# A change to a kernel

A Trainium2 kernel in raw Bass. Each change is traced through the code before it is run; then its result is given, and at the end why.

## The inputs

From the reference program:

~~~python
kernel_name = 'mk_cond_seq_d4_seqx_r2_d945b5'
~~~

The reference program's inputs, by name, type and shape:

~~~text
x: float32 [2, 2048, 512]
itok_B_0_15: int32 [2]
itok_B_34_63: int32 [2]
fside_Bx16xSxS_0: float32 [2, 16, 2048, 2048]
condB_theta: float32 [2]
condB_phi: float32 [2]
condB_safetyscore: float32 [2]
mask_Bx1xSxS_bk0: bool [2, 1, 2048, 2048]
L0_cond_down_W: float32 [128, 512]
L0_cond_down_b: float32 [128]
L0_cond_up_W: float32 [512, 128]
L0_cond_up_b: float32 [512]
L0_cond_expert_W: float32 [16, 128, 128]
L0_cond_expert_b: float32 [16, 128]
L0_cond_domain_emb: float32 [16, 128]
L0_cond_ln_gamma: float32 [512]
L0_cond_ln_beta: float32 [512]
L1_cond_W_ada: float32 [512, 1024]
L1_cond_b_ada: float32 [1024]
L1_cond_Wq: float32 [512, 512]
L1_cond_bq: float32 [512]
L1_cond_Wk: float32 [512, 512]
L1_cond_bk: float32 [512]
L1_cond_Wv: float32 [512, 512]
L1_cond_bv: float32 [512]
L1_cond_Wo: float32 [512, 512]
L1_cond_bo: float32 [512]
L1_cond_W1: float32 [512, 2048]
L1_cond_b1: float32 [2048]
L1_cond_W2: float32 [2048, 512]
L1_cond_b2: float32 [512]
L1_cond_g2: float32 [512]
L1_cond_beta2: float32 [512]
L3_cond_U: float32 [512, 32]
L3_cond_V: float32 [512, 32]
L3_cond_safety_bias: float32 [512]
L3_cond_gate_w1: float32 [128, 512]
L3_cond_gate_b1: float32 [128]
L3_cond_gate_w2: float32 [1, 128]
L3_cond_gate_b2: float32 [1]
L3_cond_resp_w: float32 [512, 32]
L3_cond_resp_b: float32 [512]
~~~

## The kernel

This version passes the check below. Parts that the changes do not touch are left out, as marked.

~~~python
import math
from contextlib import ExitStack
import numpy as np
import concourse.bass as bass
from concourse import mybir
F32 = mybir.dt.float32
F32R = mybir.dt.float32r
BF16 = mybir.dt.bfloat16
I32 = mybir.dt.int32
U8 = mybir.dt.uint8
ALU = mybir.AluOpType
ACT = mybir.ActivationFunctionType
AX = mybir.AxisListType
P = 128
D = 512
DC = D // P
HEADS = 16
HD = D // HEADS
FF = 2048
FC = FF // P
ADAPT = 128
EXPERTS = 16
RANK = 32
TOK = 512
TJ = TOK // P
LN_EPS = 1e-5
GS_EPS = 1e-8
MASKED = -1.0e38
MAX_FLOOR = -3.0e37
C_FREQ, C_IOTA, C_IDENT, C_STACK = 0, 2, 2 + EXPERTS, 2 + EXPERTS + P
C_COLS = C_STACK + 2 * HD
TWO_PI_HI, TWO_PI_MID = 6.28125, 0.0019350051879882812
TWO_PI_LO = 2 * math.pi - TWO_PI_HI - TWO_PI_MID
ROUND_MAGIC = 12582912.0
SIN_MAX = 3.1415925
class Parts:
    pass
def after(eng, sem, n):
    if not isinstance(n, int) or n > 0:
        eng.wait_ge(sem, n)
def shape_constants():
    half = D // 2
    freqs = np.exp(np.arange(half, dtype=np.float32) * np.float32(-math.log(10000.0) / (half - 1)))
    out = np.zeros((P, C_COLS), np.float32)
    out[:, C_FREQ:C_FREQ + 2] = freqs.astype(np.float32).reshape(2, P).T
    out[:, C_IOTA:C_IOTA + EXPERTS] = np.arange(EXPERTS, dtype=np.float32)
    out[:, C_IDENT:C_IDENT + P] = np.eye(P, dtype=np.float32)
    out[:, C_STACK:C_STACK + 2 * HD] = np.tile(np.eye(2 * HD, dtype=np.float32), (2, 1))
    return out
def rows(ap, n=P):
    return ap.rearrange("(a n) -> a n", a=1).broadcast_to([n, ap.shape[0]])
class Chain:
    def __init__(self, eng, sem, base):
        self.eng, self.sem, self.base, self.n = eng, sem, base, 0
    def __call__(self, ins):
        self.n += 1
        ins.then_inc(self.sem, 1)
        self.eng.wait_ge(self.sem, self.base + self.n)
    def pipelined(self, ins):
        self.n += 1
        ins.then_inc(self.sem, 1)
        self.eng.wait_ge(self.sem, self.base + self.n - 1)
    def settle(self):
        self.eng.wait_ge(self.sem, self.base + self.n)
def embed_weights(nc, ctx):
    def sb(name, shape, dt=F32):
        return ctx.enter_context(nc.sbuf_tensor(name, shape, dt))
# ... lines 68 to 82 left out
def embed_stage(nc, net, em):
    B, S = net.B, net.S
    NB = S // TOK
    NT = B * NB
    MPR = B * S // P // NT
    GS_STEPS = [2] + [4] * (NT - 3) + [5] * 2
    GS_FIRST = [sum(GS_STEPS[:n]) for n in range(NT + 1)]
    with ExitStack() as ctx:
        def sb(name, shape, dt=F32):
            return ctx.enter_context(nc.sbuf_tensor(name, shape, dt))
        def sem(name):
            return ctx.enter_context(nc.semaphore(name))
# ... lines 95 to 97 left out
        def net_sem(name):
            return net.ctx_stack.enter_context(nc.semaphore(name))
# ... lines 100 to 108 left out
        with ExitStack() as early:
            w_ada = early.enter_context(nc.sbuf_tensor("em_w_ada", [P, DC, 2 * D], F32))
            experts = early.enter_context(nc.sbuf_tensor("em_experts", [P, EXPERTS, P], F32))
# ... lines 112 to 128 left out
        NA = 4 * B + 4 * B
# ... lines 130 to 155 left out
        ps_t = [ctx.enter_context(nc.psum_tensor(f"em_ps_t{i}", [P, 512], F32)) for i in range(2)]
        ps_q = [ctx.enter_context(nc.psum_tensor(f"em_ps_q{i}", [P, 512], F32)) for i in range(3)]
        ps_u = [ctx.enter_context(nc.psum_tensor(f"em_ps_u{i}", [P, 512], F32)) for i in range(2)]
        ps_d = ctx.enter_context(nc.psum_tensor("em_ps_d", [P, 512], F32))
# ... lines 160 to 222 left out
        def batch_of(n):
            return n // NB
        def chunk_x(n, c):
            return c if n == 0 else 4 + 8 * (n - 1) + c
        def chunk_x1(n, c):
            return 8 + 8 * n + c if n < NT - 1 else 4 + 8 * n + c
# ... lines 229 to 269 left out
            def spread_ada_rows():
                sp.wait_ge(s_adrc, 2)
                sp.dma_start(net.ada, ada_rows[:]).then_inc(s_ada_st, 16)
                sp.wait_ge(s_ada_st, 16)
                for b in range(B):
                    sp.dma_start(net.ada_scale[:, b, :], rows(net.ada[b, 0:D])).then_inc(s_ada_in, 16)
                    sp.dma_start(net.ada_shift[:, b, :], rows(net.ada[b, D:2 * D])).then_inc(s_ada_in, 16)
# ... lines 277 to 312 left out
            def to_columns(src, t, c):
                after(pe, s_tev, t - 1)
                for j in range(TJ):
                    last = pe.transpose(ps_t[t % 2][:, j * P:(j + 1) * P], src[:, j, c * P:(c + 1) * P], ident)
                last.then_inc(s_tr, 1)
            def x_columns(n, chunks):
                pe.wait_ge(s_x, 16 * (n + 1))
                for c in chunks:
                    to_columns(x_in, chunk_x(n, c), c)
            def x1_columns(n, chunks):
                pe.wait_ge(s_u, 4 * n + 4)
                for c in chunks:
                    to_columns(rows_of[n % 2], chunk_x1(n, c), c)
# ... lines 326 to 349 left out
            def down_project(n):
                after(pe, s_hid2, n)
                after(pe, s_gst, GS_FIRST[n])
                if n == 0:
                    pe.wait_ge(s_dn, 2 * 16)
                for c in range(DC):
                    pe.wait_ge(s_tev, chunk_x(n, c) + 1)
                    last = pe.matmul(ps_d[:], down[:, c, :], x_t[:, c, :], start=(c == 0), stop=(c == DC - 1))
                last.then_inc(s_down, 1)
            def expert(n):
                pe.wait_ge(s_gelu, n + 1)
                pe.wait_ge(s_expw, batch_of(n) + 1)
                pe.matmul(ps_d[:], net.exp_w[:, batch_of(n), :], hid[:], start=True, stop=True).then_inc(s_exp, 1)
            def up_project(n, parts):
                pe.wait_ge(s_hid2, n + 1)
                if n == 0:
                    pe.wait_ge(s_upw, 4 * 16)
                for j in parts:
                    after(pe, s_res, 4 * n + j - 1)
                    pe.matmul(ps_u[j % 2][:], hid2[:, j * P:(j + 1) * P], up[:], start=True, stop=True).then_inc(s_up, 1)
            def gs_dots(n, k):
                i = GS_FIRST[n] + k
                if k == 0:
                    pe.wait_ge(s_hid2, n + 1)
                pe.wait_ge(s_gsr, i + 1)
                pe.matmul(ps_d[:, 0:2 * (RANK + 1)], ones[:], gs_part[:].rearrange("p m r -> p (m r)"),
                          start=True, stop=True).then_inc(s_dot, 1)
            def ada_matmuls():
                pe.wait_ge(s_wada, 16)
                pe.wait_ge(s_silu, 1)
                for k in range(2):
                    for c in range(DC):
                        last = pe.matmul(ps_q[k][0:B, :], sig[:, c * B:(c + 1) * B], w_ada[:, c, k * D:(k + 1) * D],
                                         start=(c == 0), stop=(c == DC - 1))
                    last.then_inc(s_adt, 1)
            def ada_columns():
                pe.wait_ge(s_adrc, 2)
                for o in range(2 * DC):
                    last = pe.transpose(ps_q[2][:, o * B:(o + 1) * B], ada_rows[:, o * P:(o + 1) * P], ident[0:B, 0:B])
                last.then_inc(s_adr, 1)
# ... lines 390 to 490 left out
            def sines():
                act.wait_ge(s_ang, 1)
                act.activation(sins[:], ang[:], ACT.Sin).then_inc(s_sin, 1)
                act.wait_ge(s_sin, 1)
                act.activation(sig[:], sins[:, 0:4 * B], ACT.Sigmoid).then_inc(s_sig, 1)
            def take_x(n, chunks):
                for c in chunks:
                    t = chunk_x(n, c)
                    act.wait_ge(s_tr, t + 1)
                    act.activation(x_t[:, c, :], ps_t[t % 2][:], ACT.Copy).then_inc(s_tev, 1)
            def take_x1(n, chunks):
                b = batch_of(n)
                act.wait_ge(s_adc, 1)
                for c in chunks:
                    t = chunk_x1(n, c)
                    act.wait_ge(s_tr, t + 1)
                    o = 2 * DC * b + c
                    act.activation(x1_t[n % 2][:, c, :], ps_t[t % 2][:], ACT.Identity, bias=ada_col[:, o + DC:o + DC + 1],
                                   scale=ada_col[:, o:o + 1]).then_inc(s_tev, 1)
            def take_qk(p, i):
                k, c = divmod(i, 4)
                g = 12 * p + i
                act.wait_ge(s_qk, 8 * p + i + 1)
                if p == 0 and i == 0:
                    act.wait_ge(s_qw, 3 * 16)
                after(act, s_split, 8 * p + i - 1)
                act.activation(qk32[:, i % 2, :], ps_q[g % 3][:], ACT.Identity,
                               bias=bqk[:, k, c:c + 1]).then_inc(s_qk32, 1)
            def unit_rows(n):
                act.wait_ge(s_nmr, n + 1)
                res = rows_of[n % 2]
                for j in range(TJ):
                    act.activation(res[:, j, :], res[:, j, :], ACT.Identity, bias=nmr[:, j:j + 1],
                                   scale=rstd[:, 1, j:j + 1]).then_inc(s_u, 1)
            def mask(p, j):
                w = MPR * p + j
                act.wait_ge(s_mk_in, 16 * (p + 1))
                after(act, s_mk_st[w % 2], 16 * (w // 2))
                act.activation(mask_out[:, w % 2, :], mask_in[:, j, :], ACT.Copy, scale=MASKED).then_inc(s_mk, 1)
# ... lines 530 to 566 left out
            def gs_norms(n, k):
                i = GS_FIRST[n] + k
                pool.wait_ge(s_n2, i + 1)
                glink = Chain(pool, s_gpool, i)
                glink(pool.tensor_tensor(gs_norm[:, 2:4], gs_norm[:, 0:2], half_of[:], ALU.pow))
                pool.tensor_tensor(gs_norm[:, 2:4], gs_norm[:, 2:4], gs_eps[:], ALU.add).then_inc(s_nrm, 1)
            def root(n, half):
                link = Chain(pool, s_plink, 4 + 2 * n + half)
                pool.wait_ge(s_mv, 2 * n + half + 1)
                link(pool.tensor_tensor(rstd[:, half, :], mv[:, half, :, 1], eps[:], ALU.add))
                pool.tensor_tensor(rstd[:, half, :], rstd[:, half, :], minus_half[:], ALU.pow).then_inc(s_rs, 1)
# ... lines 578 to 595 left out
            def gs_products(src, step):
                step(v.tensor_tensor(gs_prod[:], src[:], src[:, :, :, 0:1].broadcast_to([P, 2, DC, RANK + 1]), ALU.mult))
                v.tensor_reduce(gs_part[:], gs_prod[:].rearrange("p m c r -> p m r c"), AX.X, ALU.add).then_inc(s_gsr, 1)
            dots = ps_d[:, 0:2 * (RANK + 1)].rearrange("p (m r) -> p m r", m=2)
            def gs_squares(n, k):
                dve.wait_ge(s_dot, GS_FIRST[n] + k + 1)
                v.tensor_copy(gs_norm[:, 0:2].unsqueeze(2), dots[:, :, 0:1]).then_inc(s_n2, 1)
# ... lines 603 to 618 left out
            def split(p, i):
                k, c = divmod(i, 4)
                slink = Chain(dve, s_split_link, 8 * p + i)
                dve.wait_ge(s_qk32, 8 * p + i + 1)
                if c == 0:
                    after(dve, s_qk_st[k], 32 * p)
                frm = qk32[:, i % 2, :]
                factor = unscale if k == 0 else 1.0
                slink(v.tensor_scalar(qk_hi[:, k, c, :], frm, factor, None, ALU.mult))
                v.scalar_tensor_tensor(qk_lo[:, k, c, :], frm, factor, qk_hi[:, k, c, :].bitcast(F32),
                                       ALU.mult, ALU.subtract).then_inc(s_split, 1)
            def residual(n, j):
                dve.wait_ge(s_up, 4 * n + j + 1)
                if j == 0:
                    dve.wait_ge(s_xup, 4 * n + 4)
                    if n >= 2:
                        dve.wait_ge(s_tr, chunk_x1(n - 2, DC - 1) + 1)
                        dve.wait_ge(s_u_st[n % 2], 16 * (n // 2))
                v.tensor_tensor(rows_of[n % 2][:, j, :], ps_u[j % 2][:], x_up[:, j, :], ALU.add).then_inc(s_res, 1)
            def add_up_bias(n, parts):
                for j in parts:
                    dve.wait_ge(s_x, 16 * (n + 1))
                    v.tensor_tensor(x_up[:, j, :], x_in[:, j, :], up_b[:], ALU.add).then_inc(s_xup, 1)
            def row_stats(n, half, j):
                dve.wait_ge(s_res if half == 0 else s_x0, 4 * n + j + 1)
                return v.bn_stats(stats[:, j, :], rows_of[n % 2][:, j, :])
            def moments(n, half, last):
                link = Chain(dve, s_link, 2 * n + half)
                link(last)
                v.memset(wait_cell[:], 0.0)
                for j in range(TJ):
                    last = v.bn_aggr(mv[:, half, j, :], stats[:, j, :])
                last.then_inc(s_mv, 1)
            def centred(n, j):
                if j == 0:
                    dve.wait_ge(s_mv, 2 * n + 1)
                v.scalar_tensor_tensor(rows_of[n % 2][:, j, :], rows_of[n % 2][:, j, :], mv[:, 0, j, 0:1], gamma[:], ALU.subtract,
                                       ALU.mult).then_inc(s_cen, 1)
            def affine(n, j):
                if j == 0:
                    dve.wait_ge(s_rs, 2 * n + 1)
                dve.wait_ge(s_cen, 4 * n + j + 1)
                v.scalar_tensor_tensor(rows_of[n % 2][:, j, :], rows_of[n % 2][:, j, :], rstd[:, 0, j:j + 1], beta[:], ALU.mult,
                                       ALU.add).then_inc(s_x0, 1)
            def minus_mean(n):
                dve.wait_ge(s_rs, 2 * n + 2)
                v.scalar_tensor_tensor(nmr[:], mv[:, 1, :, 0], -1.0, rstd[:, 1, :], ALU.mult, ALU.mult).then_inc(s_nmr, 1)
            def take_v(p, j):
                g = 12 * p + 8 + j
                dve.wait_ge(s_v, 4 * p + j + 1)
                if j == 0:
                    after(dve, s_v_st, 16 * p)
                if p == 0 and j == 0:
                    dve.wait_ge(s_vw, 2 * 16)
                v.tensor_tensor(v_out[:, :, j, :], ps_q[g % 3][:].rearrange("p (h d) -> p h d", d=HD),
                                bv[:].rearrange("p (h d) -> p h d", d=HD), ALU.add).then_inc(s_v_out, 1)
# ... lines 675 to 677 left out
            def take_end(k):
                dve.wait_ge(s_end, k + 1)
                v.tensor_copy(*ends[k]).then_inc(s_end_out, 1)
# ... lines 681 to 727 left out
            def silu():
                dve.wait_ge(s_sig, 1)
                v.tensor_tensor(sig[:], sig[:], sins[:, 0:4 * B], ALU.mult).then_inc(s_silu, 1)
            def take_ada_rows():
                dve.wait_ge(s_bada, 16)
                for k in range(2):
                    part = slice(k * D, (k + 1) * D)
                    dve.wait_ge(s_adt, k + 1)
                    v.tensor_tensor(ada_rows[:, part], ps_q[k][0:B, :], b_ada[:, part], ALU.add).then_inc(s_adrb, 1)
                dve.wait_ge(s_adrb, 1)
                v.tensor_scalar(ada_rows[:, 0:D], ada_rows[:, 0:D], 1.0, None, ALU.add).then_inc(s_adrc, 1)
                dve.wait_ge(s_adrb, 2)
                v.nop().then_inc(s_adrc, 1)
            def take_ada_columns():
                dve.wait_ge(s_adr, 1)
                v.tensor_copy(ada_col[:].rearrange("p (b k c) -> p k c b", b=B, k=2),
                              ps_q[2][:, 0:2 * DC * B].rearrange("p (k c b) -> p k c b", k=2, c=DC)).then_inc(s_adc, 1)
            def rotation_rows():
                for b in range(B):
                    for k in range(2):
                        st = sins[:, 4 * B + 2 * k * B + b:4 * B + 2 * k * B + b + 1]
                        ct = sins[:, 5 * B + 2 * k * B + b:5 * B + 2 * k * B + b + 1]
                        cv = net.rot_c[:, b, :].rearrange("p (n f) -> p n f", f=4)
                        sv = net.rot_s[:, b, :].rearrange("p (n f) -> p n f", f=4)
                        for q in range(2):
                            v.tensor_copy(cv[:, :, 2 * k + q], ct.to_broadcast([P, P]))
                        v.tensor_copy(sv[:, :, 2 * k], st.to_broadcast([P, P]))
                        v.tensor_scalar(sv[:, :, 2 * k + 1], st.to_broadcast([P, P]), -1.0, None, ALU.mult)
# ... lines 756 to 877 left out
def attention_buffers(nc, net, ctx, place):
    S = net.S
    RING = 8
    SPAN = RING * P
    def sb(name, shape, dt=F32):
        return place.enter_context(nc.sbuf_tensor(name, shape, dt))
    def sem(name):
        return ctx.enter_context(nc.semaphore(name))
# ... lines 886 to 889 left out
    def kqv(i):
        at.k_st[i] = sb(f"at_k_stack{i}", [P, S], F32R)
        at.q_st[i] = sb(f"at_q_stack{i}", [P, SPAN], F32R)
        at.v_sb[i] = sb(f"at_v{i}", [P, S // P, HD])
# ... lines 894 to 912 left out
    B, QH = net.B, S // SPAN
# ... lines 914 to 918 left out
    def read_bias(sp, s, b, h, t):
        sp.dma_start(at.tiles[s][:], bias_v[b, h, t]).then_inc(at.s_bias[s], 16)
    def read_kq(sp, i, b, h, q):
        for part in range(4):
            rows_of = slice(part, P, 4)
            sp.dma_start(at.k_st[i][rows_of].bitcast(F32), kv[part // 2][h, b]).then_inc(at.s_kin[i], 16)
            sp.dma_start(at.q_st[i][rows_of].bitcast(F32), qv[part % 2][h, b, q]).then_inc(at.s_qin[i], 16)
    def read_v(sp, i, b, h):
        to = at.v_sb[i][:].rearrange("p (t j) d -> p t (j d)", j=TJ)
        sp.dma_start(to, vv[b, h]).then_inc(at.s_vin[i], 16)
    def read_mask(sp, s, w):
        sp.dma_start(at.negm[s][:], mask_v[w]).then_inc(at.s_nm[s], 16)
    at.read_bias, at.read_kq, at.read_v, at.read_mask = read_bias, read_kq, read_v, read_mask
    return at
def attention_stage(nc, net):
    B, S = net.B, net.S
    QB = S // P
    RING = 8
    PCOLS = S - 256
    HALF = S // 2
    SPAN = RING * P
    QH = S // SPAN
    NH = B * QH * HEADS
    NU = NH * RING
    NP = NU // 2
    KT = S // P
    CH = S // 512
    QUART = KT // 2
    TB = 3
    def place(u):
        n, s = divmod(u, RING)
        bq, h = divmod(n, HEADS)
        b, qh = divmod(bq, QH)
        return n, s, b, qh, h
    with ExitStack() as ctx:
        def sb(name, shape, dt=F32):
            return ctx.enter_context(nc.sbuf_tensor(name, shape, dt))
        def sem(name):
            return ctx.enter_context(nc.semaphore(name))
        tiles, k_st, q_st, v_sb, negm, p_t = net.at.tiles, net.at.k_st, net.at.q_st, net.at.v_sb, net.at.negm, net.at.p_t
        cx_sb, cx_all, rmin, rsum, rinv = net.at.cx_sb, net.at.cx_all, net.at.rmin, net.at.rsum, net.at.rinv
        ps_s = ctx.enter_context(nc.psum_tensor("at_ps_s", [P, S], F32))
        ps_p = [ctx.enter_context(nc.psum_tensor(f"at_ps_p{i}", [P, 512], F32)) for i in range(TB)]
        ps_c = ctx.enter_context(nc.psum_tensor("at_ps_c", [P, 512], F32))
        s_bias, s_nm, s_kin, s_qin = net.at.s_bias, net.at.s_nm, net.at.s_kin, net.at.s_qin
        s_vin, s_pool = net.at.s_vin, net.at.s_pool
        s_qk = sem("at_qk_done")
        s_sc = sem("at_scores_ready")
        s_exp = sem("at_exp_ready")
        s_pt = [sem(f"at_probs_transposed{i}") for i in range(TB)]
        s_pe = [sem(f"at_probs_t_ready{i}") for i in range(TB)]
        s_pv = sem("at_pv_done")
        s_cxs = sem("at_ctx_parts_ready")
        s_cxm = sem("at_ctx_summed")
        s_cxo = sem("at_ctx_ready")
        s_rv = sem("at_rinv_ready")
        s_st = [sem(f"at_ctx_stored{i}") for i in range(RING // 2)]
        def bank(u, c):
            x = u * CH + c
            return x % TB, x // TB
        block = ctx.enter_context(nc.Block())
        @block.sync
        def _(sp):
            at = net.at
            def load_bias(u):
                n, s, b, qh, h = place(u)
                if u >= RING:
                    for c in range(CH):
                        k, i = bank(u - RING, c)
                        if c >= CH - TB:
                            sp.wait_ge(s_pt[k], i + 1)
                at.read_bias(sp, s, b, h, qh * RING + s)
            def load_kq(n):
                _, _, b, qh, h = place(n * RING)
                i = n % 2
                after(sp, s_qk, 2 * RING * (n - 1))
                at.read_kq(sp, i, b, h, qh)
            def load_v(n):
                _, _, b, qh, h = place(n * RING)
                after(sp, s_pv, 4 * (n - 1))
                at.read_v(sp, n % 2, b, h)
            def load_mask(w):
                if w >= RING:
                    v = (w // RING * HEADS - 1) * RING + w % RING
                    sp.wait_ge(s_pool, v + 1)
                    sp.wait_ge(s_qk, 2 * v + 2)
                at.read_mask(sp, w % RING, w)
            def load_ffn():
                for i in range(2):
                    sp.wait_ge(s_st[i], 16)
                    sp.wait_ge(s_st[i + 2], 16)
                sp.dma_start(net.cx[:], net.ctx.rearrange("(t j p) d -> t p j d", j=TJ, p=P)[0]).then_inc(net.s_cx, 16)
                sp.dma_start(net.res[:], net.unit.rearrange("(t j p) d -> t p j d", j=TJ, p=P)[0]).then_inc(net.s_x1, 16)
                sp.dma_start(net.b1[:], net.given["b1"]).then_inc(net.s_ffw, 16)
                for to, a in ((net.g2, "g2"), (net.beta2, "beta2")):
                    for c in range(DC):
                        part = net.given[a][c * P:(c + 1) * P].rearrange("(p a) -> p a", a=1)
                        sp.dma_start(to[:, c:c + 1], part).then_inc(net.s_ffw, 16)
                sp.wait_ge(s_qk, 2 * RING * (NH - 1))
                sp.dma_start(net.wo[:], net.given["Wo"].rearrange("(c p) n -> p c n", p=P)).then_inc(net.s_ffw, 16)
                for to, a in ((net.bo, "bo"), (net.b2, "b2")):
                    sp.dma_start(to[:], rows(net.given[a])).then_inc(net.s_ffw, 16)
            for u in range(at.early, RING):
                load_bias(u)
                load_mask(u)
            for stored, count in at.embed_stores:
                sp.wait_ge(stored, count)
            for n in range(NH):
                for s in range(RING):
                    ahead, si, _, _, hi = place(n * RING + s + 2)
                    if hi == HEADS - 1 and ahead + 1 < NH:
                        load_mask((ahead // HEADS + 1) * RING + si)
                    if n + 1 < NH:
                        load_bias((n + 1) * RING + s)
                        if s == 0:
                            load_kq(n + 1)
                        if s == 2:
                            load_v(n + 1)
            load_ffn()
        @block.gpsimd
        def _(pool):
            for u in range(net.at.early, NU):
                n, s, b, qh, h = place(u)
                pool.wait_ge(s_bias[s], 16 * (n + 1))
                if h == 0:
                    pool.wait_ge(s_nm[s], 16 * (n // HEADS + 1))
                pool.tensor_tensor(tiles[s][:, 0:PCOLS], tiles[s][:, 0:PCOLS], negm[s][:, 0:PCOLS],
                                   ALU.add).then_inc(s_pool, 1)
        @block.tensor
        def _(pe):
            ident = net.consts[:, C_IDENT:C_IDENT + P]
            stack = net.consts[:, C_STACK:C_STACK + 2 * HD]
            def qk(u, a):
                n, s, b, qh, h = place(u)
                if s == 0 and a == 0:
                    pe.wait_ge(s_kin[n % 2], 64 * (n // 2 + 1))
                    pe.wait_ge(s_qin[n % 2], 64 * (n // 2 + 1))
                after(pe, s_sc, 2 * (u - 1) + a + 1)
                for c in range(a * CH // 2, (a + 1) * CH // 2):
                    out = ps_s[:, c * 512:(c + 1) * 512]
                    masked = (c + 1) * 512 > PCOLS
                    last = pe.matmul(out, q_st[n % 2][:, s * P:(s + 1) * P], k_st[n % 2][:, c * 512:(c + 1) * 512],
                                     start=True, stop=not masked)
                    if masked:
                        lo = max(PCOLS, c * 512)
                        if h == 0:
                            pe.wait_ge(s_nm[s], 16 * (n // HEADS + 1))
                        last = pe.matmul(ps_s[:, lo:(c + 1) * 512], net.ident_bf[:], negm[s][:, lo:(c + 1) * 512],
                                         start=False, stop=True)
                last.then_inc(s_qk, 1)
            def transposes(u, chunks):
                s = u % RING
                for c in chunks:
                    if c == 0:
                        pe.wait_ge(s_exp, u + 1)
                    k, i = bank(u, c)
                    after(pe, s_pe[k], i)
                    for y in range(4):
                        t = 4 * c + y
                        last = pe.transpose(ps_p[k][:, y * P:(y + 1) * P], tiles[s][:, t * P:(t + 1) * P], ident)
                    last.then_inc(s_pt[k], 1)
            def pv(pr):
                n = pr * 2 // RING
                after(pe, s_cxo, pr)
                if pr % 4 == 0:
                    pe.wait_ge(s_vin[n % 2], 16 * (n // 2 + 1))
                for u in (2 * pr, 2 * pr + 1):
                    for c in range(CH):
                        k, i = bank(u, c)
                        pe.wait_ge(s_pe[k], i + 1)
                for i in range(QUART):
                    for g in range(4):
                        half, j = divmod(g, 2)
                        t = half * QUART + i
                        last = pe.matmul(ps_c[g * HD:(g + 1) * HD, 0:P], v_sb[n % 2][:, t, :], p_t[pr % 2][:, j, t, :],
                                         start=(i == 0), stop=(i == QUART - 1))
                last.then_inc(s_pv, 1)
            def parts_sum(pr):
                pe.wait_ge(s_cxs, pr + 1)
                pe.matmul(ps_c[:, P:P + 2 * HD], cx_sb[:], stack, start=True, stop=True).then_inc(s_cxm, 1)
            for u in range(2):
                qk(u, 0)
                qk(u, 1)
            for p in range(NP + 2):
                u = 2 * p
                if u + 2 < NU:
                    qk(u + 2, 0)
                    qk(u + 2, 1)
                if p >= 2:
                    parts_sum(p - 2)
                if p < NP:
                    transposes(u, (0, 1))
                    if u + 3 < NU:
                        qk(u + 3, 0)
                    transposes(u, (2, 3))
                    transposes(u + 1, (0,))
                    if u + 3 < NU:
                        qk(u + 3, 1)
                    transposes(u + 1, (1, 2, 3))
                if 1 <= p <= NP:
                    pv(p - 1)
        @block.scalar
        def _(act):
            cxv = net.ctx.rearrange("(b q t p) c -> (b q) p t c", p=P, t=RING, q=QH)
            def exp(u):
                s = u % RING
                act.wait_ge(s_sc, 2 * u + 2)
                act.activation(tiles[s][:, :], tiles[s][:, :], ACT.Exp, bias=rmin[:, s, 1:2], scale=-1.0,
                               accum_out=rsum[:, s:s + 1]).then_inc(s_exp, 1)
            def take(u, c):
                k, i = bank(u, c)
                pr, j = divmod(u, 2)
                after(act, s_pv, pr - 1)
                act.wait_ge(s_pt[k], i + 1)
                act.activation(p_t[pr % 2][:, j, 4 * c:4 * c + 4, :].rearrange("p t q -> p (t q)"), ps_p[k][:],
                               ACT.Copy).then_inc(s_pe[k], 1)
            def store(pr):
                if (pr // 4) % HEADS == HEADS - 1:
                    act.wait_ge(s_cxo, pr + 1)
                    of = slice(2 * (pr % 4), 2 * (pr % 4) + 2)
                    act.dma_start(cxv[pr // (4 * HEADS)][:, of, :], cx_all[:, of, :]).then_inc(s_st[pr % 4], 16)
            exp(0)
            for p in range(NP + 3):
                u = 2 * p
                if 1 <= p <= NP:
                    take(u - 1, 1)
                if p < NP:
                    exp(u + 1)
                    for c in range(3):
                        take(u, c)
                    if u + 2 < NU:
                        exp(u + 2)
                    take(u + 1, 2)
                    take(u + 1, 3)
                if p >= 3:
                    store(p - 3)
            for i in range(RING // 2):
                act.wait_ge(s_st[i], 16 * B * QH)
        @block.vector
        def _(dve):
            v = nc.vector
            def scores(u, a):
                s = u % RING
                if a == 0:
                    dve.wait_ge(s_pool, u + 1)
                else:
                    dve.wait_ge(s_sc, 2 * u + 1)
                dve.wait_ge(s_qk, 2 * u + a + 1)
                half = tiles[s][:, a * HALF:(a + 1) * HALF]
                v.tensor_tensor_reduce(out=half, in0=ps_s[:, a * HALF:(a + 1) * HALF], in1=half, scale=-1.0,
                                       scalar=-MAX_FLOOR if a == 0 else rmin[:, s, 0:1], op0=ALU.add, op1=ALU.min,
                                       accum_out=rmin[:, s, a:a + 1]).then_inc(s_sc, 1)
            def take(u, c):
                k, i = bank(u, c)
                pr, j = divmod(u, 2)
                after(dve, s_pv, pr - 1)
                dve.wait_ge(s_pt[k], i + 1)
                v.tensor_copy(p_t[pr % 2][:, j, 4 * c:4 * c + 4, :].rearrange("p t q -> p (t q)"),
                              ps_p[k][:]).then_inc(s_pe[k], 1)
            def context(pr):
                n, s, b, qh, h = place(2 * pr)
                dve.wait_ge(s_cxm, pr + 1)
                v.reciprocal(rinv[:], rsum[:, s:s + 2]).then_inc(s_rv, 1)
                after(dve, s_st[s // 2], 16 * (n // HEADS))
                dve.wait_ge(s_rv, pr + 1)
                v.tensor_tensor(cx_all[:, s:s + 2, h * HD:(h + 1) * HD],
                                ps_c[:, P:P + 2 * HD].rearrange("p (j d) -> p j d", j=2),
                                rinv[:].unsqueeze(2).broadcast_to([P, 2, HD]), ALU.mult).then_inc(s_cxo, 1)
            def parts(pr):
                dve.wait_ge(s_pv, pr + 1)
                v.tensor_copy(cx_sb[:], ps_c[:, 0:P]).then_inc(s_cxs, 1)
            for u in range(2):
                scores(u, 0)
                scores(u, 1)
            scores(2, 0)
            for p in range(NP + 2):
                u = 2 * p
                if u + 2 < NU:
                    scores(u + 2, 1)
                if p >= 2:
                    context(p - 2)
                if p < NP:
                    take(u, 3)
                    take(u + 1, 0)
                if u + 3 < NU:
                    scores(u + 3, 0)
                    scores(u + 3, 1)
                if 1 <= p <= NP:
                    parts(p - 1)
                if u + 4 < NU:
                    scores(u + 4, 0)
def ffn_stage(nc, net):
    B, S = net.B, net.S
    NB = S // TOK
    NT = B * NB
    GH = D // 4
    with ExitStack() as ctx:
        def sb(name, shape, dt=F32):
            return ctx.enter_context(nc.sbuf_tensor(name, shape, dt))
        def sem(name):
            return ctx.enter_context(nc.semaphore(name))
        cx, res, b1, g2, beta2 = net.cx, net.res, net.b1, net.g2, net.beta2
        wo, bo, b2 = net.wo, net.bo[:], net.b2[:]
        w1 = sb("ff_w1", [P, DC, FF])
        w2 = sb("ff_w2", [P, FC, D])
        minus_half = sb("ff_minus_half", [P, 1])
        eps = sb("ff_eps", [P, 1])
        t2 = sb("ff_cols", [P, DC, TOK])
        hn = sb("ff_norm", [P, TJ, D])
        hn_t = sb("ff_norm_t", [P, DC, TOK])
        hid = sb("ff_hid", [P, FC, TOK])
        x2 = sb("ff_x2", [P, TJ, D])
        x3 = sb("ff_x3", [P, TJ, D])
        swap = sb("ff_swap", [P, D])
        stats = sb("ff_stats", [P, TJ, 6])
        mv = sb("ff_mv", [P, TJ, 2])
        wait_cell = sb("ff_wait_cell", [P, 1])
        rstd = sb("ff_rstd", [P, TJ])
        y = sb("ff_y", [P, TJ, D])
        resp = sb("ff_resp", [P, D])
        resp_bias = sb("ff_resp_bias", [2 * RANK, D], F32R)
        gw1 = sb("ff_gate_w1", [P, DC, GH])
        gb1 = sb("ff_gate_b1", [P, 1])
        gw2 = sb("ff_gate_w2", [P, 1])
        gb2 = sb("ff_gate_b2", [P, 1])
        safe = sb("ff_safety", [P, B])
        ones = sb("ff_ones", [P, P])
        share = sb("ff_share", [2 * RANK, P], F32R)
        feats = sb("ff_feats", [P, NT, P])
        col_sums = sb("ff_col_sums", [P, NT, DC])
        pooled = sb("ff_pooled", [P, DC])
        h1 = sb("ff_gate_hidden", [P, 1])
        act_in = sb("ff_gate_out", [P, 1])
        mod = sb("ff_mod", [P, B])
        strength = sb("ff_strength", [P, B])
        ps_t = [ctx.enter_context(nc.psum_tensor(f"ff_ps_t{i}", [P, 512], F32)) for i in range(4)]
        ps_m = [ctx.enter_context(nc.psum_tensor(f"ff_ps_m{i}", [P, 512], F32)) for i in range(4)]
        s_cx, s_x1, s_w = net.s_cx, net.s_x1, net.s_ffw
        s_w1_in = sem("ff_w1_in")
        s_w2_in = sem("ff_w2_in")
        s_gw = sem("ff_gate_weights_in")
        s_rw = sem("ff_resp_in")
        s_sbo = sem("ff_shift_bias_ready")
        s_rb = sem("ff_resp_bias_ready")
        s_ct = sem("ff_ctx_transposed")
        s_ct_out = sem("ff_ctx_t_ready")
        s_wo = sem("ff_wo_done")
        s_x1m = sem("ff_x1_scaled")
        s_x1b = sem("ff_x1_bias_ready")
        s_res = sem("ff_res_ready")
        s_mv = sem("ff_moments")
        s_rs = sem("ff_rstd_ready")
        s_hn = sem("ff_norm_ready")
        s_x2 = sem("ff_x2_ready")
        s_ht = sem("ff_norm_transposed")
        s_ht_out = sem("ff_norm_t_ready")
        s_w1 = sem("ff_w1_done")
        s_gelu = sem("ff_gelu_ready")
        s_w2 = sem("ff_w2_done")
        s_x2w = sem("ff_w2_taken")
        s_x3 = sem("ff_x3_ready")
        s_xt = sem("ff_x3_transposed")
        s_xt_out = sem("ff_x3_t_ready")
        s_f = sem("ff_feats_done")
        s_f_out = sem("ff_feats_ready")
        s_link = sem("ff_dve_norm_steps")
        s_rot = sem("ff_dve_rotation_steps")
        s_glink = sem("ff_dve_gate_steps")
        s_plink = sem("ff_pool_steps")
        s_x3_st = sem("ff_x3_stored")
        s_y_in = sem("ff_y_in")
        s_back = [sem(f"ff_x3_back{i}") for i in range(NB - 1)]
        s_pl = sem("ff_pooled_ready")
        s_g1 = sem("ff_gate_hidden_done")
        s_hr = sem("ff_gate_hidden_ready")
        s_g2 = sem("ff_gate_done")
        s_sig = sem("ff_sigmoids_ready")
        s_str = sem("ff_strength_ready")
        s_r = sem("ff_response_done")
        s_y = sem("ff_sum_ready")
        s_out = sem("ff_out_stored")
        s_last = sem("ff_last_out_stored")
        LAST = NT - 1
        GATE0 = NB + 1
        turn = [2, 3, 1, 0]
        def out_tile(n):
            return n - GATE0 if GATE0 <= n < GATE0 + NB else None
        def kept(t, j):
            if t < NB:
                return y[:, j, :]
            if t == LAST:
                return x3[:, j, :]
            return w1[:, t - NB, j * D:(j + 1) * D]
        def order(t):
            return turn if t == NB + 1 or t == LAST else range(TJ)
        block = ctx.enter_context(nc.Block())
        @block.sync
        def _(sp):
            cxv = net.ctx.rearrange("(t j p) d -> t p j d", j=TJ, p=P)
            uv = net.unit.rearrange("(t j p) d -> t p j d", j=TJ, p=P)
            x3v = net.x3.rearrange("(t j p) d -> t p j d", j=TJ, p=P)
            ov = net.out.rearrange("b (t j p) d -> (b t) p j d", j=TJ, p=P)
            sp.dma_start(w1[:], net.given["W1"].rearrange("(c p) n -> p c n", p=P)).then_inc(s_w1_in, 16)
            sp.dma_start(w2[:], net.given["W2"].rearrange("(c p) n -> p c n", p=P)).then_inc(s_w2_in, 16)
            for g in range(4):
                sp.dma_start(resp[g * RANK:(g + 1) * RANK, :], net.given["resp_wT"]).then_inc(s_rw, 16)
            sp.dma_start(y[0:2 * RANK, 0, :], rows(net.given["resp_b"], 2 * RANK)).then_inc(s_rw, 16)
            sp.dma_start(y[0:2 * RANK, 1, :], rows(net.given["safety_bias"], 2 * RANK)).then_inc(s_rw, 16)
            sp.dma_start(gw1[:], net.given["gate_w1T"].rearrange("(c p) j -> p c j", p=P)).then_inc(s_gw, 16)
            sp.dma_start(gb1[:], net.given["gate_b1"].rearrange("(p a) -> p a", a=1)).then_inc(s_gw, 16)
            sp.dma_start(gw2[:], net.given["gate_w2"].rearrange("a p -> p a")).then_inc(s_gw, 16)
            sp.dma_start(gb2[:], rows(net.given["gate_b2"])).then_inc(s_gw, 16)
            sp.dma_start(safe[:], rows(net.given["safety"])).then_inc(s_gw, 16)
            for n in range(NT + 1):
                p, o = n - 1, out_tile(n)
                if 1 <= n < NT:
                    sp.wait_ge(s_x2, 4 * p + 4)
                    sp.wait_ge(s_hn, 4 * p + 4)
                    sp.dma_start(res[:], uv[n]).then_inc(s_x1, 16)
                if o is not None:
                    sp.wait_ge(s_x3_st, 16 * (o + 1))
                    if o == 0:
                        sp.wait_ge(s_rb, 1)
                    else:
                        sp.wait_ge(s_out, 16 * o)
                    sp.dma_start(y[:], x3v[o]).then_inc(s_y_in, 16)
                if n + 1 < NT:
                    sp.wait_ge(s_ct, 4 * n + 4)
                    sp.dma_start(cx[:], cxv[n + 1]).then_inc(s_cx, 16)
                if n == NT:
                    sp.wait_ge(s_w1, FC * NT)
                    sp.wait_ge(s_x3_st, 16 * LAST)
                    for i in range(NB - 1):
                        sp.dma_start(w1[:, i, :].rearrange("p (j d) -> p j d", j=TJ), x3v[NB + i]).then_inc(s_back[i], 16)
                if o is not None:
                    sp.wait_ge(s_y, 4 * o + 4)
                    sp.dma_start(ov[o], y[:]).then_inc(s_out, 16)
                if 1 <= n < NT:
                    sp.wait_ge(s_x3, 4 * p + 4)
                    sp.dma_start(x3v[p], x3[:]).then_inc(s_x3_st, 16)
            for i in range(NB - 1):
                t = NB + i
                sp.wait_ge(s_y, 4 * t + 4)
                sp.dma_start(ov[t], w1[:, i, :].rearrange("p (j d) -> p j d", j=TJ)).then_inc(s_last, 16)
            for k, j in enumerate(order(LAST)):
                sp.wait_ge(s_y, 4 * LAST + k + 1)
                sp.dma_start(ov[LAST][:, j, :], x3[:, j, :]).then_inc(s_last, 16)
            sp.wait_ge(s_out, 16 * NB)
            sp.wait_ge(s_last, 16 * (NB - 1 + TJ))
        @block.tensor
        def _(pe):
            ident = net.consts[:, C_IDENT:C_IDENT + P]
            pe.wait_ge(s_w, 16 * net.n_ffw)
            def to_columns(src, c, done):
                for j in range(TJ):
                    last = pe.transpose(ps_t[c][:, j * P:(j + 1) * P], src[:, j, c * P:(c + 1) * P], ident)
                last.then_inc(done, 1)
            def w1_groups(n, first, end):
                p = n - 1
                for f in range(first, end):
                    if f >= 12 or 4 <= f < 8:
                        pe.wait_ge(s_gelu, FC * p + f - 3)
                    elif f >= 8:
                        if n < NT:
                            pe.wait_ge(s_res, 4 * n + f - 8 + 1)
                        else:
                            pe.wait_ge(s_gelu, FC * p + f - 3)
                            if f == 8:
                                pe.wait_ge(s_f_out, n - 1)
                    elif n >= 2:
                        pe.wait_ge(s_x2w, 4 * (p - 1) + f + 1)
                    for k in range(DC):
                        if f == 0:
                            pe.wait_ge(s_ht_out, 4 * p + k + 1)
                        last = pe.matmul(ps_m[f % 4][:], w1[:, k, f * P:(f + 1) * P], hn_t[:, k, :],
                                         start=(k == 0), stop=(k == DC - 1))
                    last.then_inc(s_w1, 1)
            def project_feats(z, bank):
                for c in range(DC):
                    pe.wait_ge(s_xt_out, 4 * z + c + 1)
                    for j in range(TJ):
                        last = pe.matmul(bank[j * RANK:(j + 1) * RANK, 0:P], net.basis[:, c, :],
                                         t2[:, c, j * P:(j + 1) * P], start=(c == 0), stop=(c == DC - 1))
                last.then_inc(s_f, 1)
            def gate_hidden(b):
                pe.wait_ge(s_pl, b + 1)
                for c in range(DC):
                    last = pe.matmul(ps_t[0][:, 0:1], gw1[:, c, :], pooled[:, c:c + 1], start=(c == 0), stop=(c == DC - 1))
                last.then_inc(s_g1, 1)
            def gate_out(b):
                pe.wait_ge(s_hr, b + 1)
                pe.matmul(ps_t[0][:, 1:2], ones[:], h1[:], start=True, stop=True).then_inc(s_g2, 1)
            def response(t, banks, free):
                if t == 0:
                    pe.wait_ge(s_rb, 1)
                for j in order(t):
                    free(j)
                    pe.matmul(banks[j][:], share[:], resp_bias[:], start=True, stop=False)
                for j in order(t):
                    pe.matmul(banks[j][:], feats[j * RANK:(j + 1) * RANK, t, :], resp[j * RANK:(j + 1) * RANK, :],
                              start=False, stop=True).then_inc(s_r, 1)
# ... lines 1420 to 1491 left out
            def after_gate(j):
                if j == 1:
                    pe.wait_ge(s_f_out, NT)
                if j == 0:
                    pe.wait_ge(s_sig, 2)
# ... lines 1497 to 1502 left out
            def gelus(p, first, end):
                for f in range(first, end):
                    act.wait_ge(s_w1, FC * p + f + 1)
                    if p >= 1 and f == 0:
                        act.wait_ge(s_w2, 4 * p)
                    act.activation(hid[:, f, :], ps_m[f % 4][:], ACT.Gelu_apprx_sigmoid,
                                   bias=b1[:, f:f + 1]).then_inc(s_gelu, 1)
            def take_x3(z):
                for c in range(DC):
                    act.wait_ge(s_xt, 4 * z + c + 1)
                    if c == 0:
                        act.wait_ge(s_wo, 4 * min(z + 2, NT))
                        after(act, s_f, z)
                    act.activation(t2[:, c, :], ps_t[c][:], ACT.Identity,
                                   accum_out=col_sums[:, z, c:c + 1]).then_inc(s_xt_out, 1)
            def take_feats(z, bank):
                act.wait_ge(s_f, z + 1)
                act.activation(feats[:, z, :], bank[:, 0:P], ACT.Copy).then_inc(s_f_out, 1)
            def modulate(b):
                if b == 0:
                    act.wait_ge(s_gw, 5 * 16)
                act.activation(mod[:, b:b + 1], safe[:, b:b + 1], ACT.Sigmoid)
            def gate(b):
                act.wait_ge(s_g2, b + 1)
                act.activation(act_in[:], ps_t[0][:, 1:2], ACT.Sigmoid, bias=gb2[:, 0:1]).then_inc(s_sig, 1)
# ... lines 1528 to 1590 left out
            def prepare():
                glink(v.memset(ones[:], 1.0))
                glink(v.tensor_scalar(share[:], ones[0:2 * RANK, :], 1.0 / RANK, None, ALU.mult))
                dve.wait_ge(s_rw, 6 * 16)
                glink(v.tensor_tensor(y[0:2 * RANK, 0, :], y[0:2 * RANK, 0, :], y[0:2 * RANK, 1, :], ALU.add))
                glink(v.tensor_copy(resp_bias[:], y[0:2 * RANK, 0, :]))
                low = slice(RANK, 2 * RANK)
                v.tensor_tensor(resp_bias[low, :], y[low, 0, :], resp_bias[low, :].bitcast(F32),
                                ALU.subtract).then_inc(s_rb, 1)
            def residual(n, j):
                dve.wait_ge(s_x1b, 4 * n + j + 1)
                dve.wait_ge(s_wo, 4 * n + j + 1)
                v.tensor_tensor(res[:, j, :], ps_m[j][:], res[:, j, :], ALU.add).then_inc(s_res, 1)
            def moments(n, j):
                link = Chain(dve, s_link, 4 * n + j)
                dve.wait_ge(s_res, 4 * n + j + 1)
                link(v.bn_stats(stats[:, j, :], res[:, j, :]))
                v.memset(wait_cell[:], 0.0)
                v.bn_aggr(mv[:, j, :], stats[:, j, :]).then_inc(s_mv, 1)
            def normalize(n, j):
                dve.wait_ge(s_rs, 4 * n + j + 1)
                if j == 0:
                    after(dve, s_ht, 4 * n)
                v.tensor_scalar(hn[:, j, :], res[:, j, :], mv[:, j, 0:1], rstd[:, j:j + 1],
                                ALU.subtract, ALU.mult).then_inc(s_hn, 1)
# ... lines 1616 to 1631 left out
            def pool_columns(b):
                dve.wait_ge(s_xt_out, 4 * NB * (b + 1))
                v.tensor_reduce(pooled[:], col_sums[:, b * NB:(b + 1) * NB, :].rearrange("p t c -> p c t"), AX.X,
                                ALU.add).then_inc(s_pl, 1)
            def gate(b):
                dve.wait_ge(s_g1, b + 1)
                if b == 0:
                    dve.wait_ge(s_gw, 5 * 16)
                glink(v.tensor_scalar(h1[:], ps_t[0][:, 0:1], 1.0 / S, gb1[:, 0:1], ALU.mult, ALU.add))
                v.tensor_scalar(h1[:], h1[:], 0.0, gw2[:, 0:1], ALU.max, ALU.mult).then_inc(s_hr, 1)
            def scale_gate(b):
                dve.wait_ge(s_sig, b + 1)
                v.tensor_tensor(strength[:, b:b + 1], act_in[:], mod[:, b:b + 1], ALU.mult).then_inc(s_str, 1)
            def finish(t, banks):
                b = t // NB
                if t < NB:
                    dve.wait_ge(s_y_in, 16 * (t + 1))
                elif t < LAST:
                    dve.wait_ge(s_back[t - NB], 16)
                dve.wait_ge(s_str, b + 1)
                for k, j in enumerate(order(t)):
                    dve.wait_ge(s_r, 4 * t + k + 1)
                    v.scalar_tensor_tensor(kept(t, j), banks[j][:], strength[:, b:b + 1], kept(t, j), ALU.mult,
                                           ALU.add).then_inc(s_y, 1)
# ... lines 1656 to 1680 left out
def build_program(nc, t, out):
    B, S = t["x"].shape[0], t["x"].shape[1]
    def scratch(name, shape, dt=F32):
        return nc.dram_tensor(name, shape, dt, kind="Internal").ap()
    with ExitStack() as ctx:
        def sb(name, shape, dt=F32):
            return ctx.enter_context(nc.sbuf_tensor(name, shape, dt))
# ... lines 1688 to 1712 left out
        with ExitStack() as place:
            net.at = attention_buffers(nc, net, ctx, place)
            net.b1 = place.enter_context(nc.sbuf_tensor("ff_b1", [P, FC], F32))
            net.g2 = place.enter_context(nc.sbuf_tensor("ff_g2_columns", [P, DC], F32))
            net.beta2 = place.enter_context(nc.sbuf_tensor("ff_beta2_columns", [P, DC], F32))
            net.cx = place.enter_context(nc.sbuf_tensor("ff_ctx", [P, TJ, D], F32))
            net.res = place.enter_context(nc.sbuf_tensor("ff_res", [P, TJ, D], F32))
# ... lines 1720 to 1725 left out
        net.s_cx = ctx.enter_context(nc.semaphore("ff_ctx_in"))
        net.s_x1 = ctx.enter_context(nc.semaphore("ff_x1_in"))
        net.s_ffw = ctx.enter_context(nc.semaphore("ff_weights_in"))
# ... lines 1729 to 1733 left out
    def flip(m):
        return np.ascontiguousarray(m.T)
    def columns(v):
        return flip(v.reshape(-1, P))
# ... lines 1738 to 1757 left out
def kernel(**inputs):
    from concourse import bacc
    from concourse.bass_utils import run_bass_kernel_spmd
    nc = bacc.Bacc("TRN2", target_bir_lowering=False, num_devices=1)
    arrays = layout(inputs)
    t = {name: nc.dram_tensor(f"in_{name}", a.shape, mybir.dt.from_np(a.dtype), kind="ExternalInput").ap()
         for name, a in arrays.items()}
    shape = arrays["x"].shape
    out = nc.dram_tensor("out_0", shape, F32, kind="ExternalOutput").ap()
    build_program(nc, t, out)
    r = run_bass_kernel_spmd(nc, [{f"in_{name}": a for name, a in arrays.items()}], core_ids=[0])
    return r.results[0]["out_0"]
~~~

## The check

Each version is built for the chip and then run in the instruction-level simulator with its race detector on. The run must end, and the outputs must be finite and agree with the reference within bounds. A version can fail by a data race, a semaphore race, a deadlock, NaN or inf, wrong values, a read of memory that it has not written, or a refusal by the build. The simulator fills memory that was never written with NaN and refuses most reads of bytes that still belong to an earlier tile.

## Change 1, to the kernel above

~~~diff
--- before.py
+++ after.py
@@ -1141,6 +1141,8 @@
             for p in range(NP + 3):
                 u = 2 * p
                 if 1 <= p <= NP:
+                    if p % 2 == 0:
+                        take(u - 1, 0)
                     take(u - 1, 1)
                 if p < NP:
                     exp(u + 1)
@@ -1199,7 +1201,8 @@
                     context(p - 2)
                 if p < NP:
                     take(u, 3)
-                    take(u + 1, 0)
+                    if p % 2 == 0:
+                        take(u + 1, 0)
                 if u + 3 < NU:
                     scores(u + 3, 0)
                     scores(u + 3, 1)
~~~

### Trace

1. The diff, hunk by hunk.
 - Hunk 1, scalar queue of `attention_stage`: for even `p` from 2 to `NP`, `take(u - 1, 0)` is added in front of `take(u - 1, 1)`. It reads a bank of `ps_p`, writes `p_t[pr % 2][:, 1, 0:4, :]`, waits `s_pv` and `s_pt[k]`, and increments `s_pe[k]`.
 - Hunk 2, vector queue: `take(u + 1, 0)` now runs only for even `p`. It had the same buffers and semaphores.

2. Is every chunk 0 of an odd unit still taken exactly once? The vector engine takes unit 2p+1 for p = 0, 2, 4 and so on, giving units 1, 5, 9. The scalar engine at p = 2 has u = 4 and takes unit 3; at p = 4 it takes unit 7. `NP = NU // 2` with `NU = NH * RING`, so NP = 4·NH is even, and at p = NP the scalar engine takes unit 2·NP-1, the last one. Coverage is complete, with no double take.

3. Is the new scalar operation legal? It is the existing `act.activation(... ps_p[k][:], ACT.Copy)`, with a 512-column fp32 PSUM source and an SBUF destination. The Trainium skill's PSUM page lets ScalarE read PSUM. The form is already used for chunks 0 to 3 by this queue, and no new name appears.

4. Bank numbers. The calls use chunks 0 to 3, so the tensor loop covers a unit with CH = 4. `bank(u, c)` gives x = 4u + c, bank x % 3, use x // 3. For pair p = 1:
 - unit 2: x = 8, 9, 10, 11 on banks 2, 0, 1, 2, uses 2, 3, 3, 3;
 - unit 3: x = 12, 13, 14, 15 on banks 0, 1, 2, 0, uses 4, 4, 4, 5.
 Chunks 0 and 3 of one unit share a bank: x = 12 and x = 15 are both on bank 0.

5. First trip, p = 0, where the diff changes nothing. The vector engine takes x = 3 and x = 4. The scalar engine takes x = 0, 1, 2, then 6 and 7; x = 5 waits for its p = 1. Transposing x = 7 (bank 1, use 2) needs `s_pe[1]` at 2, from x = 1 and x = 4. Both come from takes that do not follow x = 7 on their queues. This trip runs.

6. Trip p = 1 on the tensor queue. `after(pe, s_pe[k], i)` asks for the take three chunks back.
 - x = 8 needs x = 5, the scalar engine's first take at p = 1.
 - x = 9 and x = 10 need x = 6 and x = 7, taken at scalar p = 0.
 - x = 11 and x = 12 need x = 8 and x = 9, from scalar `take(2, 0)` and `take(2, 1)`.
 - x = 13 needs x = 10, from `take(2, 2)`; x = 14 needs x = 11, from vector `take(2, 3)`.
 - x = 15 waits for `s_pe[0]` at 5. Uses 0 to 4 of bank 0 are x = 0, 3, 6, 9, 12, so the take of x = 12, `take(3, 0)`, is required.

7. Who supplies `take(3, 0)` now? The vector queue skips it at p = 1, since 1 % 2 is not 0. The scalar queue has it at the head of p = 2. In front of that, at scalar p = 1, stand `take(u + 1, 2)` and `take(u + 1, 3)`, that is x = 14 and x = 15. The latter does `act.wait_ge(s_pt[k], i + 1)` with k = 0, i = 5, so it waits for `s_pt[0]` at 6. That sixth increment is `last.then_inc(s_pt[k], 1)` on the transposes of x = 15.

8. The cycle: the tensor queue holds x = 15 until `s_pe[0]` is 5; the fifth increment comes from scalar `take(3, 0)`; that lies behind scalar `take(3, 3)`, which waits for x = 15 to be transposed. Could another increment reach bank 0 first? The next bank-0 chunk is x = 18 (unit 4, chunk 2), transposed by PE only after x = 15. `s_pe[0]` stays at 4 and `s_pt[0]` at 5.

9. Does the vector queue get out or race earlier? At p = 1 it runs `take(2, 3)`, then `scores(5, 0)` and `scores(5, 1)`. PE issues both `qk(5, ...)` halves before `transposes(u + 1, (1, 2, 3))`, so these can finish. Then it does `parts(0)`, whose `pv(0)` PE would issue only after x = 15, and it stalls on `s_pv`. The skipped copy removes a wait on `s_pt[0]`, but `scores(5, ...)` keeps its own waits on `s_pool`, `s_qk` and `s_sc`, and touches tile 5 and `ps_s`, not bank 0 of `ps_p`.

10. Is the shared increment of `s_pe[k]` a semaphore race before the stall? Per bank, each take waits for its own transposes, and those wait for the previous take, so increments follow one at a time whichever engine makes them.

11. Parts of `attention_buffers` and `build_program` are left out; the cycle uses only printed waits. Coverage and operands close. The circular wait at unit 3, chunk 3 holds on every schedule and comes before the first moved take can execute. The forecast is a deadlock in the attention stage at p = 1.

Verdict before the run: it deadlocks (chance of passing: 2 in 100).

### Result

The version deadlocked.

~~~text
DeadlockException: Deadlock detected!
simulate(): machine quiescent with 31 timeline(s) still parked — deadlock:
  core 0 I-33291: parked on SemWait { wait: SyncWait { sync_type: semaphore, id: 195, ant_name: Some("at_probs_transposed0"), wait_mode: sem_ge_imm, wait_value: Some(6), wait_reg: None }, receive_overhead_ns: 8 }
  core 0 I-3871: parked on SemWait { wait: SyncWait { sync_type: semaphore, id: 195, ant_name: Some("at_probs_transposed0"), wait_mode: sem_ge_imm, wait_value: Some(6), wait_reg: None }, receive_overhead_ns: 0 }
  core 0 I-39344: parked on SemWait { wait: SyncWait { sync_type: semaphore, id: 201, ant_name: Some("at_pv_done"), wait_mode: sem_ge_imm, wait_value: Some(1), wait_reg: None }, receive_overhead_ns: 7 }
  core 0 I-6669: parked on SemWait { wait: SyncWait { sync_type: semaphore, id: 103, ant_name: Some("at_bias_in3"), wait_mode: sem_ge_imm, wait_value: Some(32), wait_reg: None }, receive_overhead_ns: 35 }
[cut]
~~~

## Trying a fix

Steps 6 to 8 found this fault. `at_probs_transposed0` at 6 is what scalar `take(3, 3)` and sync `load_bias(11)` wait for; `at_pv_done` at 1 is vector `parts(0)`, and `at_bias_in3` at 32 is the pool's unit 11. The list is cut and omits the tensor wait. The repair must put scalar `take(3, 0)` before `take(3, 3)`.

~~~diff
--- before.py
+++ after.py
@@ -1142,6 +1142,4 @@
                 u = 2 * p
                 if 1 <= p <= NP:
-                    if p % 2 == 0:
-                        take(u - 1, 0)
                     take(u - 1, 1)
                 if p < NP:
@@ -1151,4 +1149,6 @@
                     if u + 2 < NU:
                         exp(u + 2)
+                    if p % 2 == 1:
+                        take(u + 1, 0)
                     take(u + 1, 2)
                     take(u + 1, 3)
~~~

At odd `p` the scalar queue now takes chunk 0 of unit u+1 before chunks 2 and 3. Its transposes need only `take(u, 1)`, already made, so the circle opens. Even `p` stays with the vector engine, and `NP - 1` is odd, so the last unit is covered once. Each bank's takes still alternate with its transposes, which keeps `s_pe` and `p_t` ordered. The remaining risk is a wait that the vector queue no longer makes; its other waits appear sufficient. Chance of passing: 93 in 100.

The patched version passed the check.

The run confirms that the circle is open and that the race detector finds nothing in this order; the patched version was not run on a chip. The patch cures the fault and keeps the whole split between engines. It gives up the delay of the moved copy into the next trip. The forecast's "need only `take(u, 1)`" is too narrow: the chunks of unit u+1 also wait for `exp(u + 1)`, and the tensor queue first issues `transposes(u, (2, 3))`, whose chunk 3 needs `take(u, 0)`. Both stand earlier on the scalar queue.

## Why change 1 failed

The code's waits decide it: a copy that frees a bank may not stand, on an in-order queue, behind a wait for that bank's next use. Before the change `take(3, 0)` ran on the vector queue at p = 1, with no such wait in front of it. The Trainium skill gives ScalarE a strict FIFO queue and makes TensorE's matmuls start in program order, so a chip would hang too (not run).

The trace in hindsight. The forecast was right, and by the real cause; steps 6 to 8 decided it, and their counts hold. The message bears out step 9's stall of the vector queue on `s_pv`. Step 10's claim that shared increments on `s_pe[k]` stay ordered is supported by the patched version, which passed with both engines still making them. The cycle rested on no left-out line.

To carry over. When a copy that frees a ring slot moves, to another engine's queue or to a later place on its own, check that it does not sit behind a wait that needs the producer's next or a later use of that slot; trace a trip where the item count and the ring size put both on one bank.
